# A change to a kernel

A Trainium2 kernel in raw Bass. Each change is traced through the code before it is run; then its result is given, and at the end why.

## The inputs

From the reference program:

~~~python
kernel_name = 'mk_sandwich_d1_jaxref_r4_ad9cb4'
~~~

The reference program's inputs, by name, type and shape:

~~~text
L0_attn_x: float32 [8, 1024, 256]
L0_attn_W_DQ: float32 [256, 64]
L0_attn_W_UQ: float32 [64, 256]
L0_attn_W_QR: float32 [64, 128]
L0_attn_W_DKV: float32 [256, 64]
L0_attn_W_UK: float32 [64, 256]
L0_attn_W_UV: float32 [64, 256]
L0_attn_W_KR: float32 [256, 8]
L0_attn_W_O: float32 [256, 256]
L0_ffn_integration_weight: float32 [256]
L0_ffn_mu: float32 [256]
L0_ffn_router_w1: float32 [256, 64]
L0_ffn_router_b1: float32 [64]
L0_ffn_router_w2: float32 [64, 8]
L0_ffn_router_b2: float32 [8]
L0_ffn_halt_w1: float32 [256, 64]
L0_ffn_halt_b1: float32 [64]
L0_ffn_halt_w2: float32 [64, 1]
L0_ffn_halt_b2: float32 [1]
L0_ffn_expert_w1: float32 [8, 512, 64]
L0_ffn_expert_b1: float32 [8, 64]
L0_ffn_expert_w2: float32 [8, 64, 768]
L0_ffn_expert_b2: float32 [8, 768]
L0_ffn_shared_w1: float32 [512, 64]
L0_ffn_shared_b1: float32 [64]
L0_ffn_shared_w2: float32 [64, 768]
L0_ffn_shared_b2: float32 [768]
L0_ffn_shared_weight: float32 []
L0_ffn_refine_w1: float32 [256, 512]
L0_ffn_refine_b1: float32 [512]
L0_ffn_refine_w2: float32 [512, 256]
L0_ffn_refine_b2: float32 [256]
~~~

## The kernel

This version passes the check below. Parts that the changes do not touch are left out, as marked.

~~~python
from contextlib import ExitStack
import numpy as np
import concourse.bass as bass
from concourse import mybir
F32 = mybir.dt.float32
F32R = mybir.dt.float32r
# ... lines 7 to 12 stand in the diff
BATCH, SEQ, D = 8, 1024, 256
TOKENS = BATCH * SEQ
TILES = SEQ // P
HEADS, HEAD, ROPE_DIM = 16, 16, 8
# ... lines 17 to 23 left out
BLOCK = 512
BT = BLOCK // P
EXPERTS, HIDDEN = 8, 64
MC = EXPERTS * HIDDEN // P
# ... lines 28 to 34 left out
    for name, shape, dt in tensors:
# ... lines 36 to 38 left out
class Late:
    WIDTH = 14592
    def __init__(self, nc, ctx):
        def sb(name, shape, dt=F32):
            return ctx.enter_context(nc.sbuf_tensor(name, shape, dt))
        self.start = -(-nc.sbuf_base // 32) * 32
        sb("late", [P, self.WIDTH + 8])
        shapes = (("w1", (2, 4, 5 * P)), ("w2", (2, FULL, G3)), ("w2y", (2, G3)), ("w2z", (2, G3)), ("ws2", (2, G3)), ("wr1", (2, 2, HIDDEN)))
        parts, end = place(nc, self.start, [(name, shape, F32R) for name, shape in shapes])
        self.w1, self.w2, self.w2y, self.w2z, self.ws2, self.wr1 = parts
        parts, _ = place(nc, self.start, [("raw_" + name, shape, F32) for name, shape in shapes])
        self.raw_w1, self.raw_w2, self.raw_w2y, self.raw_w2z, self.raw_ws2, self.raw_wr1 = parts
        assert end == self.start + 4 * self.WIDTH
        self.ident = sb("ident", [P, P])
        self.b1 = sb("b1", [P, 5])
        self.halt_w2 = sb("halt_w2", [P, 1])
        self.halt_b2 = sb("halt_b2", [P, 1])
        self.br1 = sb("br1", [HIDDEN, 1])
        self.wr2 = sb("wr2", [HIDDEN, EXPERTS])
        self.br2 = sb("br2", [P, EXPERTS])
        self.mu = sb("mu_all", [P, D])
        self.mu_col = sb("mu_col", [P, 2])
# ... lines 61 to 66 stand in the diff
    def loads(self, W, consts, tmp):
        out = []
        for c in range(4):
            rows, dst = slice(P * c, P * c + P), self.raw_w1[:, 1, c]
# ... lines 71 to 108 left out
def attention(nc, late, x_dram, consts_dram, w_dram, late_dram, x1_dram):
    dh, dr, heads = HEAD, ROPE_DIM, HEADS
    x_v = x_dram.rearrange("(b t p) d -> b p t d", p=P, t=TILES)
    x1_v = x1_dram.rearrange("(b t p) d -> b p t d", p=P, t=TILES)
# ... lines 113 to 116 left out
    BLOCKS = 3
# ... lines 118 to 121 left out
    STEPS = len(steps)
    ACCS = GROUPS * CHUNKS
    ALL_STEPS = BATCH * STEPS
# ... lines 125 to 134 left out
    job_at = {}
    for b in range(BATCH):
        for t, (kind, half, i) in PROJECTION.items():
# ... lines 138 to 147 stand in the diff
    with ExitStack() as ctx:
        def sb(name, shape, dt=F32):
            return ctx.enter_context(nc.sbuf_tensor(name, shape, dt))
        def sem(name):
            return ctx.enter_context(nc.semaphore(name))
# ... lines 153 to 158 stand in the diff
            ("rope_b", (512,), F32), ("kq_parts", (2, 2, 2, 512), F16), ("q_rope_parts", (2, 512), F16), ("cos", (SEQ,), F32),
            ("sin", (SEQ,), F32), ("w_latent", (2, 2, 128), F32R), ("w_kr", (2, 2, 40), F32R), ("w_qr", (2, 2, heads * dr), F32R),
# ... lines 161 to 168 left out
        k_rope_b = sb("k_rope_b", [dr, 512])
# ... lines 170 to 176 stand in the diff
        attn = sb("attn", [P, TILES, D])
        attn_t = sb("attn_t", [P, 2, 2, 512], F32R)
        x_res = sb("x_res", [P, 4, D])
        x_stats = sb("x_stats", [P, TILES, 6])
        y_stats = sb("y_stats", [P, 4, 6])
        moments = sb("moments", [P, 3, TILES])
        x_mean = sb("x_mean", [P, TILES])
        x_veps = sb("x_veps", [P, TILES])
        x_rstd = sb("x_rstd", [P, TILES])
        y_mean = sb("y_mean", [P, 4])
# ... lines 187 to 192 stand in the diff
        raw = probs[:].rearrange("p s u n -> p (s u n)")
# ... lines 194 to 202 left out
        weights_ready = sem("weights_ready")
        acc_cleared = sem("acc_cleared")
        x_loaded = sem("x_loaded")
        x_stats_ready = sem("x_stats_ready")
        x_rstd_ready = sem("x_rstd_ready")
        xn_ready = sem("xn_ready")
        job_done = sem("job_done")
        act_evac = sem("act_evac")
        dve_evac = sem("dve_evac")
# ... lines 212 to 220 left out
        pv_done = sem("pv_done")
# ... lines 222 to 227 left out
        sum_ready = sem("sum_ready")
        x_res_loaded = sem("x_res_loaded")
# ... lines 230 to 235 stand in the diff
        POOL_STEPS_HALF = 5
        @block.sync
        def _(sp):
            sp.dma_start(x_in[:], x_v[0]).then_inc(x_loaded, 16)
            sp.dma_start(ident[:], consts_dram["ident"]).then_inc(ident_in, 16)
# ... lines 241 to 265 left out
            def load_stacks(b, g):
# ... lines 267 to 274 left out
                for i, part in enumerate(K_ORDER):
                    row = i * (dh + dr) + dh
                    sp.dma_start(k_stack[row:row + dr, hs, :],
                                 k_rope_dram[b % 2, part].unsqueeze(1).to_broadcast([dr, 4, SEQ])).then_inc(stacked[g], 16)
                for i, part in enumerate(Q_ORDER):
                    row = i * (dh + dr) + dh
                    sp.dma_start(q_stack[row:row + dr, hs, :],
                                 q_rope_dram[b % 2, part, 32 * g:32 * g + 32, :].rearrange("(h r) n -> r h n", r=dr)).then_inc(stacked[g], 16)
            def load_residual(b, half):
                if (b, half) != (0, 0):
                    sp.wait_ge(sum_ready, 2 * b + half)
# ... lines 286 to 298 stand in the diff
                    sp.wait_ge(job_done, number[("XT", after, 1, 1)] + 1)
                    sp.dma_start(x_in[:], x_v[after + 1]).then_inc(x_loaded, 16)
                if 0 <= before:
                    store_rows(before, 1)
                if after < BATCH:
                    write_scratch(after, 1)
# ... lines 305 to 314 stand in the diff
            pool.memset(tri[:], exp_hi)
            pool.memset(half_neg[:], -0.5).then_inc(cleared, 1)
# ... lines 317 to 321 left out
            def then_wait(ins):
                steps_made[0] += 1
                ins.then_inc(pool_step, 1)
                pool.wait_ge(pool_step, steps_made[0])
            def k_rope(b, half):
# ... lines 327 to 330 left out
                pool.tensor_tensor(k_rope_parts[:, 1, :], k_rope_a[:], k_rope_parts[:, 0, :], ALU.subtract).then_inc(k_rope_read, 1)
            def q_rope(b, half):
                pool.wait_ge(dve_evac, dve_value[("QR", b, half, 1)])
                then_wait(pool.tensor_tensor(rope_a[:], rope_a[:], rope_b[:], ALU.add))
                then_wait(pool.tensor_copy(q_rope_parts[:, 0, :], rope_a[:]))
                then_wait(pool.tensor_tensor(q_rope_parts[:, 1, :], rope_a[:], q_rope_parts[:, 0, :], ALU.subtract))
                pool.sem_inc(q_rope_read, 1)
            def y_scale(b, half):
                pool.wait_ge(y_stats_ready, 2 * b + half + 1)
                pool.tensor_tensor(y_rstd[:], y_veps[:], half_neg[:, 0:4], ALU.pow).then_inc(y_rstd_ready, 1)
            def add_residual(b, half):
# ... lines 342 to 353 stand in the diff
                    k_rope(after, 0)
                if 0 <= before:
                    add_residual(before, 0)
# ... lines 357 to 376 left out
        def _(act):
            def read_out(job):
# ... lines 379 to 386 left out
                if kind == "LAT":
# ... lines 388 to 391 left out
                    dst, src = latent_t[64:128, 1], src[64:128]
                if kind in ("KH", "QH"):
                    if (b, half) != (0, 0):
                        act.wait_ge(scratch_written, 16 * SCRATCH_DMAS * (2 * b + half))
                    dst = kq_parts[:, 0 if kind == "KH" else 1, 0, i, :]
                if kind == "V":
                    if b >= 2:
                        act.wait_ge(pv_done, STEPS * (b - 1))
# ... lines 400 to 402 left out
                    dst = v[:, b % 2, t:t + 2, :, 0:dh]
                    src = src.rearrange("p (t h d) -> p t h d", t=2, d=dh)
                if kind == "OT":
                    if (b, half) != (0, 0):
                        pb, ph = (b, 0) if half else (b - 1, 1)
# ... lines 408 to 416 stand in the diff
                g, c, j = steps[s % STEPS]
                q0 = 128 * max(0, j - 4 * c)
                act.wait_ge(scores_ready, 2 * s + u + 1)
                if u == 0 and s >= PROB_SETS:
                    act.wait_ge(pv_done, s - PROB_SETS + 1)
                act.activation(probs[:, s % PROB_SETS, 2 * u:2 * u + 2, q0:512], psum[:, 2 * u:2 * u + 2, q0:512], ACT.Exp,
                               scale=exp_scale).then_inc(exp_done, 1)
            def copy_acc(gci):
                act.wait_ge(pv_done, last_tick(gci) + 1)
# ... lines 426 to 439 left out
        def _(dve):
# ... lines 441 to 462 left out
            def then_wait(ins):
                steps_made[0] += 1
                ins.then_inc(dve_step, 1)
                dve.wait_ge(dve_step, steps_made[0])
            def spread_of(stats, n, mean, veps):
                m = moments[:, :, 0:n]
                dve.tensor_tensor(m[:, 0], stats[:, :, 1], stats[:, :, 4], ALU.add)
                dve.tensor_tensor(m[:, 1], stats[:, :, 1], stats[:, :, 4], ALU.subtract)
                then_wait(dve.tensor_tensor(m[:, 2], stats[:, :, 2], stats[:, :, 5], ALU.add))
                dve.tensor_scalar(mean, m[:, 0], 0.5, None, ALU.mult)
                dve.tensor_scalar(m[:, 2], m[:, 2], 1.0 / D, EPS, ALU.mult, ALU.add)
                then_wait(dve.tensor_tensor(m[:, 1], m[:, 1], m[:, 1], ALU.mult))
                return dve.scalar_tensor_tensor(out=veps, in0=m[:, 1], scalar=0.25, in1=m[:, 2], op0=ALU.mult, op1=ALU.add)
# ... lines 476 to 488 left out
            def divide(gci):
                b, (g, c) = gci // ACCS, divmod(gci % ACCS, CHUNKS)
                dve.wait_ge(acc_turned, gci + 1)
                if b > 0 and g == 0:
                    dve.wait_ge(job_done, number[("OT", b - 1, c, 1)] + 1)
                turned = psum[:, ACC_BANK + gci % 2, :].rearrange("p (t u d) -> p t u d", t=4, u=4)
                then_wait(dve.reciprocal(recip[:, gci % 2], turned[:, :, :, dh]))
                dst = attn[:, 4 * c:4 * c + 4, 4 * g * dh:4 * (g + 1) * dh].rearrange("p t (u d) -> p t u d", d=dh)
                dve.tensor_tensor(dst, turned[:, :, :, 0:dh],
                                  recip[:, gci % 2].unsqueeze(3).to_broadcast([P, 4, 4, dh]),
                                  ALU.mult).then_inc(attn_ready, 1)
            def read_out(job):
# ... lines 501 to 506 stand in the diff
                        dve.wait_ge(k_rope_read, 2 * b + half)
                    dve.tensor_tensor(k_rope_a[:], src[0:dr], cos[0:dr, cols], ALU.mult)
                    dve.tensor_tensor(k_rope_b[:], src[32:32 + dr], sin[32:32 + dr, cols], ALU.mult).then_inc(dve_evac, 1)
                    return
                if kind == "QR":
                    dve.wait_ge(job_done, number[job] + 1)
                    if i == 0 and (b, half) != (0, 0):
                        dve.wait_ge(q_rope_read, 2 * b + half)
                    dst, table = ((rope_a, cos), (rope_b, sin))[i]
                    dve.tensor_tensor(dst[:], src, table[:, cols], ALU.mult).then_inc(dve_evac, 1)
# ... lines 517 to 531 left out
            def x_row_stats(b, tiles):
                dve.wait_ge(x_loaded, 16 * (b + 1))
                for t in tiles:
                    last = dve.bn_stats(x_stats[:, t, :], x_in[:, t, :])
                if t == TILES - 1:
                    then_wait(last)
            def x_moments(b):
                spread_of(x_stats, TILES, x_mean[:], x_veps[:]).then_inc(x_stats_ready, 1)
            def x_normalize(b, tiles):
                dve.wait_ge(x_rstd_ready, b + 1)
                for t in tiles:
                    last = dve.tensor_scalar(x_in[:, t, :], x_in[:, t, :], x_mean[:, t:t + 1], x_rstd[:, t:t + 1],
                                             ALU.subtract, ALU.mult)
                if t == TILES - 1:
                    last.then_inc(xn_ready, 1)
# ... lines 547 to 553 stand in the diff
                spread_of(y_stats, 4, y_mean[:], y_veps[:]).then_inc(y_stats_ready, 1)
# ... lines 555 to 562 stand in the diff
                raw_w1, raw_w2, raw_z, raw_s2, raw_r1 = late.raw_w1, late.raw_w2, late.raw_w2z, late.raw_ws2, late.raw_wr1
                bias_rows = ((0, slice(96, 96 + EXPERTS)), (1, slice(32, 32 + EXPERTS)))
                if step == 0:
                    dve.wait_ge(late_in, 16 * len(late_loads))
                    dve.tensor_scalar(late.halt_b2[:], late.halt_b2[:], 0.5, None, ALU.mult)
                    for r in (0, 64):
                        dve.tensor_copy(late.spread_w[r:r + EXPERTS], late_raw[r:r + EXPERTS].rearrange("p (i n) -> p i n", i=5))
                    last = dve.tensor_copy(w2y[:], late.raw_w2y[:])
                else:
                    dve.wait_ge(late.split, step)
                if step == 1:
                    last = dve.tensor_copy(w1[:, 0], raw_w1[:, 1])
                if step == 2:
                    last = dve.tensor_copy(w2[:, 0], raw_w2[:, 1])
                if step == 3:
                    dve.tensor_copy(wr1[:, 0], raw_r1[:, 1])
                    dve.tensor_copy(ws2[:, 0], raw_s2[:, 0])
                    for i, rows in bias_rows:
                        last = dve.tensor_copy(late_up[rows], raw_z[rows, i])
                if step == 4:
                    for i, rows in bias_rows:
                        dve.tensor_tensor(raw_z[rows, i], raw_z[rows, i], late_up[rows].bitcast(F32), ALU.subtract)
                    for i, rows in ((0, slice(0, 64)), (1, slice(64, 128))):
                        last = dve.tensor_tensor(raw_z[rows, i], raw_z[rows, i], w2y[rows, i].bitcast(F32), ALU.subtract)
                if step == 5:
                    dve.tensor_copy(late_up[96:97], raw_s2[96:97, 1])
                    last = dve.tensor_copy(w2z[:], raw_z[:])
# ... lines 590 to 595 stand in the diff
                    dve.tensor_tensor(wr1[:, 1], raw_r1[:, 1], wr1[:, 0].bitcast(F32), ALU.subtract)
                    last = dve.tensor_tensor(w1[:, 1, 2:4], raw_w1[:, 1, 2:4], w1[:, 0, 2:4].bitcast(F32), ALU.subtract)
                if step == 9:
# ... lines 599 to 610 stand in the diff
                if tick - 2 in job_at and job_at[tick - 2][0] in ON_DVE:
                    read_out(job_at[tick - 2])
                if 0 <= w - 1 < BATCH:
# ... lines 614 to 628 left out
        def _(pe):
# ... lines 630 to 637 left out
            def bank_free(job):
                if number[job] >= 2:
                    before = jobs[number[job] - 2]
                    if before[0] in ON_DVE:
                        pe.wait_ge(dve_evac, dve_value[before])
                    else:
                        pe.wait_ge(act_evac, act_value[before])
            def run(job):
# ... lines 646 to 668 left out
                if kind == "V":
                    for n in range(2):
                        rows = slice(128 * (2 * i + n), 128 * (2 * i + n) + 128)
# ... lines 672 to 678 left out
                if kind == "OR":
                    for n in range(2):
                        rows = slice(128 * (2 * i + n), 128 * (2 * i + n) + 128)
                        for k in range(2):
                            if n == 0:
                                pe.wait_ge(dve_evac, dve_value[("OT", b, half, k)])
# ... lines 685 to 690 stand in the diff
                if u == 0 and (c, j) == (0, 0):
# ... lines 692 to 718 left out
            for tick in TICKS:
                if 0 <= tick < ALL_STEPS:
                    scores(tick, 0)
                if 0 <= tick - PV_LAG < ALL_STEPS:
                    weigh(tick - PV_LAG)
                if 0 <= tick < ALL_STEPS:
                    scores(tick, 1)
# ... lines 726 to 740 stand in the diff
    def unit_of(n):
# ... lines 742 to 757 left out
        kind, k = beside(gi)
# ... lines 759 to 772 left out
    number = {job: n for n, job in enumerate(jobs)}
    def on_act(job):
        return job[0] in ("XT", "RT", "H", "LG", "HT") or job[0] == "SP" and job[3] % 2 == 0
    def on_dve(job):
        return job[0] in ("XT", "MT") or job[0] == "SP" and job[3] % 2 == 1
# ... lines 778 to 783 left out
    for job in hidden:
# ... lines 785 to 788 left out
    with ExitStack() as ctx:
        def sb(name, shape, dt=F32):
            return ctx.enter_context(nc.sbuf_tensor(name, shape, dt))
        def sem(name):
            return ctx.enter_context(nc.semaphore(name))
        psum = ctx.enter_context(nc.psum_tensor("psum_f", [P, 8, 512], F32))
        B_BANK, AG_BANK = 3, 5
        soft_psum = psum[:, B_BANK:B_BANK + 2, :].rearrange("p a n -> p (a n)")
        ident, w1, w2, w2y, w2z, ws2, wr1 = late.ident, late.w1, late.w2, late.w2y, late.w2z, late.ws2, late.wr1
# ... lines 798 to 807 stand in the diff
        hid = sb("hid", [P, 2, 2, 5, BLOCK], F32R)
        shid = sb("shid", [P, 2, 2, BLOCK], F32R)
# ... lines 810 to 813 left out
        terms = sb("terms", [P, SLOTS, 2, D])
        router_h = sb("router_h", [HIDDEN, BLOCK])
        onehot = sb("onehot", [P, BT, P])
# ... lines 817 to 831 left out
        split_step = sem("f_split_step")
# ... lines 833 to 839 stand in the diff
        xn_ready = sem("f_xn_ready")
        job_done = sem("f_job_done")
# ... lines 842 to 855 left out
        def bank(job):
            return psum[:, number[job] % 3, :]
        def job_ready(eng, job):
            eng.wait_ge(job_done, number[job] + 1)
# ... lines 860 to 866 left out
            return slice(P * t, P * t + P)
# ... lines 868 to 877 stand in the diff
                if k + XS < BLOCKS:
                    sp.wait_ge(xf_stored[k % XS], 16 * (k // XS + 1))
                    sp.dma_start(xs[:, k % XS], blk_v[k + XS]).then_inc(x_loaded[k % XS], 16)
            for q in range(XS):
                sp.wait_ge(xf_stored[q], 16 * len(range(q, BLOCKS, XS)))
        @block.gpsimd
        def _(pool):
            pool.memset(one_gelu[:], 0.0)
# ... lines 886 to 892 stand in the diff
                act_took(pool, job)
                up, low, g = hid[:, hid_set(k, it), 0], hid[:, hid_set(k, it), 1], gel[:, gel_turn[job] % GELS]
                if m == EDGE:
                    pool.tensor_tensor(low[0:64, 4], g[0:64], up[0:64, 0].bitcast(F32), ALU.subtract).then_inc(lower_made, 1)
                    pool.wait_ge(lower_made, lower_value[job] - 1)
                    pool.tensor_tensor(low[64:128, 0], g[64:128], up[64:128, 4].bitcast(F32), ALU.subtract).then_inc(lower_made, 1)
# ... lines 899 to 905 stand in the diff
            x_scale(1)
# ... lines 907 to 915 left out
        def _(act):
# ... lines 917 to 923 stand in the diff
                job_ready(act, job)
                if kind == "XT":
                    act.activation(ctx_t[:, 0, i], src, ACT.Copy, scale=-1.0 if i < 2 else 1.0).then_inc(act_read, 1)
                if kind == "RT":
                    act.activation(router_h[:], src[0:HIDDEN], ACT.Gelu, bias=br1[:]).then_inc(act_read, 1)
# ... lines 929 to 932 left out
                if kind == "HT":
                    act.activation(haltv[:, hid_set(k, it), 0], src[:, 0:BT], ACT.Tanh, bias=halt_b2[:], scale=0.5).then_inc(act_read, 1)
# ... lines 935 to 992 left out
        def _(dve):
            dve.wait_ge(late.split, late.SPLITS)
            split = [0]
            def after(ins):
# ... lines 997 to 1019 stand in the diff
                steps_made[0] += 1
# ... lines 1021 to 1027 stand in the diff
                dve.tensor_tensor(moments[:, 0], stats[:, :, 1], stats[:, :, 4], ALU.add)
                dve.tensor_tensor(moments[:, 1], stats[:, :, 1], stats[:, :, 4], ALU.subtract)
                then_wait(dve.tensor_tensor(moments[:, 2], stats[:, :, 2], stats[:, :, 5], ALU.add))
                dve.tensor_scalar(mean[:, k], moments[:, 0], 0.5, None, ALU.mult)
                dve.tensor_scalar(moments[:, 2], moments[:, 2], 1.0 / D, EPS, ALU.mult, ALU.add)
                then_wait(dve.tensor_tensor(moments[:, 1], moments[:, 1], moments[:, 1], ALU.mult))
# ... lines 1034 to 1040 stand in the diff
                then_wait(last)
                dve.tensor_tensor(xs[:, k % XS], mu[:].unsqueeze(1).to_broadcast([P, BT, D]), xs[:, k % XS],
                                  ALU.subtract).then_inc(xn_ready, 1)
            def x_lower(k, it, c):
                job = ("XT", k, it, c)
                act_took(dve, job)
                dve.scalar_tensor_tensor(out=ctx_t[:, 1, c], in0=bank(job), scalar=-1.0 if c < 2 else 1.0,
                                         in1=ctx_t[:, 0, c].bitcast(F32), op0=ALU.mult, op1=ALU.subtract).then_inc(dve_read, 1)
# ... lines 1049 to 1113 left out
            def integrate(n):
# ... lines 1115 to 1127 left out
                if it == 0:
                    then_wait(dve.tensor_tensor(q, sp_b, c.unsqueeze(2).to_broadcast([P, SLOTS, D]), ALU.mult))
                    then_wait(dve.scalar_tensor_tensor(out=r, in0=tg, scalar=1.0, in1=q, op0=ALU.add, op1=ALU.mult))
                    for s in (1, 2):
                        then_wait(dve.tensor_tensor(terms[:, 0], terms[:, 0], terms[:, s], ALU.add))
# ... lines 1133 to 1135 left out
                else:
# ... lines 1137 to 1140 left out
                    for s in range(SLOTS):
                        last = dve.scalar_tensor_tensor(out=z, in0=q[:, s], scalar=d[s], in1=z, op0=ALU.mult, op1=ALU.add)
# ... lines 1143 to 1153 stand in the diff
            mask_columns(0)
# ... lines 1155 to 1200 left out
                        coefficients(k, 1)
# ... lines 1202 to 1215 stand in the diff
            def from_x(job, w, cols, width, chunks):
                _, k, it, _ = job
# ... lines 1218 to 1227 left out
            def run(job):
                kind, k, it, i = job
                if kind == "H":
                    last = from_x(job, w1, slice(P * i, P * i + P), P, 4 if it else 2)
# ... lines 1232 to 1239 stand in the diff
                        if it == 1:
# ... lines 1241 to 1265 left out
            def second_layer(n, s):
                k, it, t = unit_of(n)
# ... lines 1268 to 1277 left out
                if n > 0:
                    pe.wait_ge(gate_read, SLOTS * (n - 1) + s + 1)
# ... lines 1280 to 1285 stand in the diff
                    last = both(shid[0:S_ROWS, hid_set(k, it), 1, tok], ws2[0:S_ROWS, 1], stop=True)
# ... lines 1287 to 1300 left out
            for item in order:
                if item[0] == "slot":
# ... lines 1303 to 1314 stand in the diff
        if k + 1 < BLOCKS:
            order += [("XT", k + 1, c) for c in range(2)]
# ... lines 1317 to 1320 left out
    number = {job: n for n, job in enumerate(order)}
    act_value = {job: n + 1 for n, job in enumerate([j for j in order if j[0] != "RF"])}
    dve_value = {job: n + 1 for n, job in enumerate([j for j in order if j[0] != "H"])}
    with ExitStack() as ctx:
        def sb(name, shape, dt=F32):
            return ctx.enter_context(nc.sbuf_tensor(name, shape, dt))
        def sem(name):
            return ctx.enter_context(nc.semaphore(name))
        psum = ctx.enter_context(nc.psum_tensor("psum_r", [P, 8, 512], F32))
        ident = late.ident
        mu_col = sb("mu_col_r", [P, 2])
# ... lines 1332 to 1336 left out
        half_neg = sb("half_neg_r", [P, BT])
        raw_f1 = sb("raw_f1", [P, 2, 2 * D])
        raw_f2 = sb("raw_f2", [P, MC, D])
        xf = sb("xf", [P, AHEAD, BT, D])
        x1 = sb("x1_r", [P, BUFS, BT, D])
        y = sb("y_r", [P, BUFS, BT, D])
        ctx_t = sb("ctx_r", [P, 2, 2, 2, BLOCK], F32R)
        hid = sb("hid_r", [P, 2, 2, MC, BLOCK], F32R)
# ... lines 1345 to 1347 left out
        y_mean = sb("y_mean_r", [P, 2, BT])
        y_veps = sb("y_veps_r", [P, 2, BT])
        y_rstd = sb("y_rstd_r", [P, 2, BT])
# ... lines 1351 to 1355 left out
        mu_part = sem("r_mu_part")
        weights_ready = sem("r_weights_ready")
# ... lines 1358 to 1360 left out
        job_done = sem("r_job_done")
# ... lines 1362 to 1367 left out
        stats_ready = sem("r_stats_ready")
        rstd_ready = sem("r_rstd_ready")
# ... lines 1370 to 1469 left out
            def after(ins):
                split[0] += 1
                ins.then_inc(split_step, 1)
                dve.wait_ge(split_step, split[0])
# ... lines 1474 to 1485 left out
            def then_wait(ins):
                steps_made[0] += 1
                ins.then_inc(dve_step, 1)
                dve.wait_ge(dve_step, steps_made[0])
# ... lines 1490 to 1492 left out
                    dve.scalar_tensor_tensor(out=ctx_t[:, k % 2, 1, c], in0=bank(("XT", k, c)), scalar=-1.0,
                                             in1=ctx_t[:, k % 2, 0, c].bitcast(F32), op0=ALU.mult, op1=ALU.subtract).then_inc(dve_read, 1)
# ... lines 1495 to 1531 left out
        def _(pe):
# ... lines 1533 to 1538 left out
            for job in order:
# ... lines 1540 to 1559 left out
                if kind == "RF":
                    pe.wait_ge(lower_made, MC * (k + 1))
                    for n in range(2):
                        t = 2 * i + n
                        rows = slice(P * t, P * t + P)
                        for m in range(MC):
                            up, low = hid[:, k % 2, 0, m, rows], hid[:, k % 2, 1, m, rows]
                            pe.matmul(out[:, D * n:D * n + D], up, wf2[:, 0, m], start=(m == 0), stop=False)
# ... lines 1568 to 1577 stand in the diff
    cos = np.repeat(np.cos(ang), 2, axis=0)
# ... lines 1579 to 1582 left out
def kernel(**inputs):
# ... lines 1584 to 1587 left out
    def given(name, a):
        arrays[name + "_dram"] = np.ascontiguousarray(a)
        return nc.dram_tensor(name + "_dram", arrays[name + "_dram"].shape, F32, kind="ExternalInput").ap()
# ... lines 1591 to 1599 left out
    consts = {"ident": given("ident", np.eye(P, dtype=np.float32)), "cos": given("cos", cos), "sin": given("sin", sin),
              "spread": given("spread", spread), "lower_no": given("lower_no", np.tril(np.ones((EXPERTS, EXPERTS), np.float32), -1))}
    x = given("x", np.asarray(inputs["L0_attn_x"]).reshape(TOKENS, D))
    attn_w, ffn_w = {}, {}
# ... lines 1604 to 1610 left out
    x1 = nc.dram_tensor("x1_scratch", (TOKENS, D), F32, kind="Internal").ap()
    xf = nc.dram_tensor("xf_scratch", (TOKENS, D), F32, kind="Internal").ap()
    out = nc.dram_tensor("out", (TOKENS, D), F32, kind="ExternalOutput").ap()
# ... lines 1614 to 1619 stand in the diff
~~~

## The check

Each version is built for the chip and then run in the instruction-level simulator with its race detector on. The run must end, and the outputs must be finite and agree with the reference within bounds. A version can fail by a data race, a semaphore race, a deadlock, NaN or inf, wrong values, a read of memory that it has not written, or a refusal by the build. The simulator fills memory that was never written with NaN and refuses most reads of bytes that still belong to an earlier tile. The race detector takes semaphore waits and drains, with what follows from them, as order. Queue order serves between TensorE's matmuls and transposes, except in the row-tile case below; on another engine it does not order a compute instruction's write after an earlier compute instruction's read, whatever the distance. It also counts as data races, when nothing orders them, two engines on one PSUM bank and 32-partition quadrant, reads included; two matmuls from different row tiles of one tiling mode into one bank and quadrant; and two Pool instructions in which different Q7 cores both read or both write the same 16 partitions, the cores being counted from each operand's start partition. A wait on an engine's compute instruction covers its earlier compute instructions. Most reads of SBUF or PSUM bytes last written under another tensor's name are refused, padding included.

## Change 1, to the kernel above

~~~diff
--- before.py
+++ after.py
@@ -7,6 +7,7 @@
 F16 = mybir.dt.float16
 BF16 = mybir.dt.bfloat16
 F8 = mybir.dt.float8e4
+I8 = mybir.dt.int8
 ALU = mybir.AluOpType
 ACT = mybir.ActivationFunctionType
 P = 128
@@ -61,6 +62,11 @@
         self.share = sb("share", [P, 4])
         self.spread_w = sb("spread_w", [P, 5, P], BF16)
         self.lower_no = sb("lower_no", [P, EXPERTS, EXPERTS])
+        self.row_scale = sb("row_scale", [P, 2, TOKENS // BLOCK, BT])
+        self.rows = -(-nc.sbuf_base // 32) * 32
+        self.x_first = nc.alloc_sbuf_tensor_at("x_first", [P, BT, D], F32, offset=self.rows)
+        self.y_last = nc.alloc_sbuf_tensor_at("y_last", [P, 4, D], F32, offset=self.rows + 4 * BT * D)
+        self.x_first_ready = ctx.enter_context(nc.semaphore("x_first_ready"))
         self.x1_stored = ctx.enter_context(nc.semaphore("x1_stored"))
         self.split = ctx.enter_context(nc.semaphore("late_split"))
     SPLITS = 10
@@ -138,10 +144,15 @@
             job_at[(b - 1) * STEPS + t] = (kind, b, half, i)
         for t, (kind, half, i) in OUTPUT.items():
             job_at[(b + 1) * STEPS + t] = (kind, b, half, i)
+    MEAN_TICK = (BATCH - 1) * STEPS + 36
+    MEAN_COLS = 6
+    job_at[MEAN_TICK + MEAN_COLS - 1] = ("MU", BATCH - 1, 0, 0)
+    SPLIT_TICK = MEAN_TICK + 1
+    X_FIRST_TICK = ALL_STEPS - 1
     jobs = [job_at[t] for t in sorted(job_at)]
     number = {job: n for n, job in enumerate(jobs)}
     ON_ACT = ("XT", "LAT", "KH", "QH", "V", "OT", "OR")
-    ON_DVE = ("XT", "LAT", "KR", "QR", "KH", "QH", "OT")
+    ON_DVE = ("XT", "LAT", "KR", "QR", "KH", "QH", "OT", "MU")
     act_value = {job: n + 1 for n, job in enumerate([job for job in jobs if job[0] in ON_ACT])}
     dve_value = {job: n + 1 for n, job in enumerate([job for job in jobs if job[0] in ON_DVE])}
     TICKS = range(-2 * STEPS, ALL_STEPS + STEPS)
@@ -153,6 +164,9 @@
         psum = ctx.enter_context(nc.psum_tensor("psum_a", [P, 8, 512], F32))
         ACC_BANK, WORK_BANK = 4, 6
         ident = late.ident
+        assert nc.sbuf_base <= late.rows
+        v = nc.alloc_sbuf_tensor_at("v", [P, 2, TILES, heads, dh + 1], F32, offset=late.rows)
+        sb("v_space", [P, late.rows - nc.sbuf_base + 4 * 2 * TILES * heads * (dh + 1)], I8)
         y = sb("y", [P, 4, D])
         early, end = place(nc, late.start, (
             ("x_in", (TILES, D), F32), ("xn_t", (2, 2, 512), F32R), ("latent_t", (2, 512), F32R), ("rope_a", (512,), F32),
@@ -170,7 +184,6 @@
         k_rope_parts = sb("k_rope_parts", [dr, 2, 512], F16)
         k_stack = sb("k_stack", [BLOCKS * (dh + dr), heads, SEQ], F16)
         q_stack = sb("q_stack", [BLOCKS * (dh + dr), heads, SEQ], F16)
-        v = sb("v", [P, 2, TILES, heads, dh + 1])
         probs = sb("probs", [P, PROB_SETS, 4, 512])
         acc_sb = sb("acc_sb", [P, 2, 512])
         recip = sb("recip", [P, 2, 4, 4])
@@ -187,6 +200,8 @@
         y_veps = sb("y_veps", [P, 4])
         y_rstd = sb("y_rstd", [P, 4])
         half_neg = sb("half_neg", [P, TILES])
+        def y_of(b, half):
+            return late.y_last if (b, half) == (BATCH - 1, 1) else y
         heads_dram = nc.dram_tensor("heads_scratch", (2, 2, 2, 2 * P, SEQ), F16, kind="Internal").ap()
         q_rope_dram = nc.dram_tensor("q_rope_scratch", (2, 2, P, SEQ), F16, kind="Internal").ap()
         k_rope_dram = nc.dram_tensor("k_rope_scratch", (2, 2, dr, SEQ), F16, kind="Internal").ap()
@@ -230,6 +245,9 @@
         x1_stored = late.x1_stored
         late_cleared = sem("late_cleared")
         late_in = sem("late_in")
+        x_first_in = sem("x_first_in")
+        x_first_stats = sem("x_first_stats")
+        x_first_rstd = sem("x_first_rstd")
         late_loads = late.loads(late_dram, consts_dram, late_raw)
         block = ctx.enter_context(nc.Block())
         N_WEIGHTS = 14
@@ -286,13 +304,19 @@
                 sp.dma_start(x_res[:], x_v[b][:, 4 * half:4 * half + 4, :]).then_inc(x_res_loaded, 16)
             def store_rows(b, half):
                 sp.wait_ge(sum_ready, 2 * b + half + 1)
-                sp.dma_start(x1_v[b][:, 4 * half:4 * half + 4, :], y[:]).then_inc(x1_stored, 16)
+                sp.dma_start(x1_v[b][:, 4 * half:4 * half + 4, :], y_of(b, half)[:]).then_inc(x1_stored, 16)
             for w in range(-1, BATCH + 1):
                 before, after = w - 1, w + 1
                 if 0 <= before:
                     load_residual(before, 0)
                     store_rows(before, 0)
                     load_residual(before, 1)
+                if w == BATCH - 1:
+                    sp.wait_ge(late_cleared, 1)
+                    for dst, src in late_loads:
+                        sp.dma_start(dst, src).then_inc(late_in, 16)
+                    sp.wait_ge(pv_done, STEPS * w)
+                    sp.dma_start(late.x_first[:], x1_dram.rearrange("(i t p) d -> i p t d", p=P, t=BT)[0]).then_inc(x_first_in, 16)
                 if after < BATCH:
                     write_scratch(after, 0)
                 if after + 1 < BATCH:
@@ -305,10 +329,6 @@
                     sp.wait_ge(scratch_written, 16 * SCRATCH_DMAS * 2 * (after + 1))
                     for g in range(GROUPS):
                         load_stacks(after, g)
-                if after == BATCH - 1:
-                    sp.wait_ge(late_cleared, 1)
-                    for dst, src in late_loads:
-                        sp.dma_start(dst, src).then_inc(late_in, 16)
         @block.gpsimd
         def _(pool):
             pool.memset(raw_kr, 0.0)
@@ -342,12 +362,16 @@
                 n = 2 * b + half + 1
                 pool.wait_ge(x_res_loaded, 16 * n)
                 pool.wait_ge(y_ready, n)
-                pool.tensor_tensor(y[:], y[:], x_res[:], ALU.add).then_inc(sum_ready, 1)
+                rows = y_of(b, half)
+                pool.tensor_tensor(rows[:], rows[:], x_res[:], ALU.add).then_inc(sum_ready, 1)
             def x_scale(b):
                 pool.wait_ge(x_stats_ready, b + 1)
                 pool.tensor_tensor(x_rstd[:], x_veps[:], half_neg[:], ALU.pow).then_inc(x_rstd_ready, 1)
             for w in range(-2, BATCH + 1):
                 before, after = w - 1, w + 1
+                if before == BATCH - 1:
+                    pool.wait_ge(x_first_stats, 1)
+                    pool.tensor_tensor(late.row_scale[:, 1, 0], x_veps[:, 0:BT], half_neg[:, 0:BT], ALU.pow).then_inc(x_first_rstd, 1)
                 if 0 <= before:
                     y_scale(before, 0)
                 if 0 <= after < BATCH:
@@ -408,9 +432,11 @@
                         act.wait_ge(job_done, number[("OR", pb, ph, 1)] + 1)
                     dst = attn_t[:, 0, i]
                 if kind == "OR":
-                    if (b, half) != (0, 0):
+                    if (b, half) == (BATCH - 1, 1):
+                        act.wait_ge(pv_done, STEPS * b)
+                    elif (b, half) != (0, 0):
                         act.wait_ge(x1_stored, 16 * (2 * b + half))
-                    dst = y[:, 2 * i:2 * i + 2, :]
+                    dst = y_of(b, half)[:, 2 * i:2 * i + 2, :]
                     src = src.rearrange("p (t n) -> p t n", t=2)
                 act.activation(dst, src, ACT.Copy).then_inc(act_evac, 1)
             def exponentials(s, u):
@@ -501,6 +527,12 @@
                 kind, b, half, i = job
                 src = psum[:, WORK_BANK + number[job] % 2, :]
                 cols = slice(512 * half, 512 * half + 512)
+                if kind == "MU":
+                    dve.wait_ge(late_in, 16 * len(late_loads))
+                    dve.wait_ge(job_done, number[job] + 1)
+                    dve.tensor_tensor(late.b1[:], late.b1[:], src[:, 0:5], ALU.add)
+                    dve.tensor_tensor(late.br1[:], late.br1[:], src[0:HIDDEN, 5:6], ALU.add).then_inc(dve_evac, 1)
+                    return
                 if kind == "KR":
                     dve.wait_ge(job_done, number[job] + 1)
                     if (b, half) != (0, 0):
@@ -547,7 +579,7 @@
             def y_row_stats(b, half, i):
                 dve.wait_ge(act_evac, act_value[("OR", b, half, i)])
                 for t in (2 * i, 2 * i + 1):
-                    last = dve.bn_stats(y_stats[:, t, :], y[:, t, :])
+                    last = dve.bn_stats(y_stats[:, t, :], y_of(b, half)[:, t, :])
                 if i == 1:
                     then_wait(last)
             def y_moments(b, half):
@@ -555,8 +587,8 @@
             def y_normalize(b, half):
                 dve.wait_ge(y_rstd_ready, 2 * b + half + 1)
                 for t in range(4):
-                    last = dve.tensor_scalar(y[:, t, :], y[:, t, :], y_mean[:, t:t + 1], y_rstd[:, t:t + 1],
-                                             ALU.subtract, ALU.mult)
+                    rows = y_of(b, half)[:, t, :]
+                    last = dve.tensor_scalar(rows, rows, y_mean[:, t:t + 1], y_rstd[:, t:t + 1], ALU.subtract, ALU.mult)
                 last.then_inc(y_ready, 1)
             def split_late(step):
                 w1, w2, w2y, w2z, ws2, wr1 = late.w1, late.w2, late.w2y, late.w2z, late.ws2, late.wr1
@@ -590,6 +622,8 @@
                 if step == 6:
                     dve.tensor_tensor(raw_s2[96:97, 1], raw_s2[96:97, 1], late_up[96:97].bitcast(F32), ALU.subtract)
                     last = dve.tensor_tensor(raw_s2[0:64, 1], raw_s2[0:64, 1], ws2[0:64, 0].bitcast(F32), ALU.subtract)
+                if step in (7, 8):
+                    dve.wait_ge(job_done, number["MU", BATCH - 1, 0, 0] + 1)
                 if step == 7:
                     last = dve.tensor_tensor(w1[:, 1, 0:2], raw_w1[:, 1, 0:2], w1[:, 0, 0:2].bitcast(F32), ALU.subtract)
                 if step == 8:
@@ -599,12 +633,30 @@
                     dve.tensor_copy(ws2[0:S_ROWS, 1], raw_s2[0:S_ROWS, 1])
                     last = dve.tensor_tensor(w2[:, 1], raw_w2[:, 1], w2[:, 0].bitcast(F32), ALU.subtract)
                 last.then_inc(late.split, 1)
+            def first_stats():
+                dve.wait_ge(x_first_in, 16)
+                for t in range(BT):
+                    last = dve.bn_stats(x_stats[:, t, :], late.x_first[:, t, :])
+                then_wait(last)
+                spread_of(x_stats[:, 0:BT], BT, late.row_scale[:, 0, 0], x_veps[:, 0:BT]).then_inc(x_first_stats, 1)
+            def first_normalize():
+                x = late.x_first
+                dve.wait_ge(x_first_rstd, 1)
+                for t in range(BT):
+                    last = dve.tensor_scalar(x[:, t, :], x[:, t, :], late.row_scale[:, 0, 0, t:t + 1], late.row_scale[:, 1, 0, t:t + 1],
+                                             ALU.subtract, ALU.mult)
+                then_wait(last)
+                dve.tensor_tensor(x[:], late.mu[:].unsqueeze(1).to_broadcast([P, BT, D]), x[:], ALU.subtract).then_inc(late.x_first_ready, 1)
             for tick in TICKS:
                 w, t = tick // STEPS, tick % STEPS
                 if 0 <= tick - 1 < ALL_STEPS:
                     clip(tick - 1)
-                if w == BATCH - 1 and 24 <= t < 24 + late.SPLITS:
-                    split_late(t - 24)
+                if tick == X_FIRST_TICK:
+                    first_stats()
+                if tick == X_FIRST_TICK + 3:
+                    first_normalize()
+                if SPLIT_TICK <= tick < SPLIT_TICK + late.SPLITS:
+                    split_late(tick - SPLIT_TICK)
                 for gci in range(ALL_ACCS):
                     if last_tick(gci) + PV_LAG + 3 == tick:
                         divide(gci)
@@ -685,6 +737,17 @@
                             last = product(bank[:, 256 * n:256 * n + 256], attn_t[:, 0, k, rows], attn_t[:, 1, k, rows],
                                            w_o[:, 0, k], w_o[:, 1, k], k == 0, k == 1)
                 last.then_inc(job_done, 1)
+            def mean_column(m):
+                job = ("MU", BATCH - 1, 0, 0)
+                bank = psum[:, WORK_BANK + number[job] % 2, :]
+                if m == 0:
+                    pe.wait_ge(late_in, 16 * len(late_loads))
+                    bank_free(job)
+                for c in range(2):
+                    w = late.raw_w1[:, 1, c, P * m:P * m + P] if m < 5 else late.raw_wr1[:, 1, c]
+                    last = pe.matmul(bank[0:w.shape[1], m:m + 1], w, late.mu_col[:, c:c + 1], start=(c == 0), stop=(c == 1))
+                if m == MEAN_COLS - 1:
+                    last.then_inc(job_done, 1)
             def scores(s, u):
                 b, (g, c, j) = s // STEPS, steps[s % STEPS]
                 q0 = 128 * max(0, j - 4 * c)
@@ -726,15 +789,17 @@
                 for gci in range(ALL_ACCS):
                     if last_tick(gci) + PV_LAG + 1 == tick:
                         turn(gci)
-                if tick in job_at:
+                if MEAN_TICK <= tick < MEAN_TICK + MEAN_COLS:
+                    mean_column(tick - MEAN_TICK)
+                elif tick in job_at:
                     run(job_at[tick])
-def mixture(nc, late, x1_dram, xf_dram, row_scale):
+def mixture(nc, late, x1_dram, xf_dram):
     blk_v = x1_dram.rearrange("(i t p) d -> i p t d", p=P, t=BT)
     xf_v = xf_dram.rearrange("(i t p) d -> i p t d", p=P, t=BT)
     BLOCKS = TOKENS // BLOCK
     SLOTS = 3
     XS, MASKS = 4, 3
-    mean, rstd = row_scale[:, 0], row_scale[:, 1]
+    mean, rstd = late.row_scale[:, 0], late.row_scale[:, 1]
     groups = [(0, 0)] + [g for k in range(BLOCKS - 1) for g in ((k + 1, 0), (k, 1))] + [(BLOCKS - 1, 1)]
     first_unit = {g: BT * i for i, g in enumerate(groups)}
     UNITS = BT * len(groups)
@@ -798,10 +863,12 @@
         b1, br1, wr2, br2 = late.b1, late.br1, late.wr2, late.br2
         halt_w2, halt_b2, mu, mu_col, share = late.halt_w2, late.halt_b2, late.mu, late.mu_col, late.share
         spread_w, lower_no = late.spread_w, late.lower_no
+        assert nc.sbuf_base <= late.rows
+        xs = nc.alloc_sbuf_tensor_at("xs", [P, XS, BT, D], F32, offset=late.rows)
+        sb("xs_space", [P, late.rows - nc.sbuf_base + 4 * XS * BT * D], I8)
         soft_b = sb("soft_b", [P, 2, SLOTS, D])
         half_neg = sb("half_neg_f", [P, BT])
         one_gelu = sb("one_gelu", [P, 2])
-        xs = sb("xs", [P, XS, BT, D])
         vs = sb("vs", [P, 2, BT, D])
         masks = sb("masks", [P, MASKS, 2, 5, BLOCK], F8)
         mask_cols = sb("mask_cols", [P, BLOCK], BF16)
@@ -833,7 +900,6 @@
         weights_ready = sem("f_weights_ready")
         share_tanh = sem("f_share_tanh")
         x_loaded = [sem(f"f_x_loaded{q}") for q in range(XS)]
-        mu_part = sem("f_mu_part")
         xf_stored = [sem(f"f_xf_stored{q}") for q in range(XS)]
         stats_ready = sem("f_stats_ready")
         rstd_ready = sem("f_rstd_ready")
@@ -868,10 +934,10 @@
         block = ctx.enter_context(nc.Block())
         @block.sync
         def _(sp):
-            sp.wait_ge(late.x1_stored, 16 * XS)
-            for k in range(XS):
+            for k in (2, 3, 1):
+                if k == 1:
+                    sp.wait_ge(late.x1_stored, 16 * BLOCKS)
                 sp.dma_start(xs[:, k], blk_v[k]).then_inc(x_loaded[k], 16)
-            sp.wait_ge(late.x1_stored, 16 * BLOCKS)
             for k in range(BLOCKS):
                 sp.wait_ge(unit_done, first_unit[k, 1] + BT)
                 sp.dma_start(xf_v[k], xs[:, k % XS]).then_inc(xf_stored[k % XS], 16)
@@ -886,7 +952,7 @@
             pool.memset(half_neg[:], -0.5).then_inc(cleared, 1)
             pool.wait_ge(cleared, 1)
             def x_scale(k):
-                pool.wait_ge(stats_ready, k + 1)
+                pool.wait_ge(stats_ready, k)
                 pool.tensor_tensor(rstd[:, k], veps[:], half_neg[:], ALU.pow).then_inc(rstd_ready, 1)
             def lower_parts(job):
                 _, k, it, m = job
@@ -899,7 +965,6 @@
                     pool.wait_ge(lower_made, lower_value[job])
                 else:
                     pool.tensor_tensor(low[:, 1 + m], g, up[:, 1 + m].bitcast(F32), ALU.subtract).then_inc(lower_made, 1)
-            x_scale(0)
             pool.wait_ge(weights_ready, 1)
             for m in (EDGE, *range(FULL)):
                 lower_parts(("H", 0, 0, m))
@@ -917,7 +982,6 @@
             act.wait_ge(cleared, 1)
             act.wait_ge(late.split, late.SPLITS)
             act.activation(share[:, 1:2], share[:, 0:1], ACT.Tanh, scale=0.5).then_inc(share_tanh, 1)
-            act.wait_ge(weights_ready, 1)
             def read_out(job):
                 kind, k, it, i = job
                 src = bank(job)
@@ -997,23 +1061,20 @@
                 split[0] += 1
                 ins.then_inc(split_step, 1)
                 dve.wait_ge(split_step, split[0])
-            dve.memset(onehot[:], 0.0)
-            after(dve.memset(terms[:], 0.0))
-            zeros = terms[:].rearrange("p s a n -> p (s a n)")[:, 0:BLOCK]
-            for q in range(2):
-                dve.tensor_scalar(shid[64:128, q, 1], zeros[64:128], 1.0, None, ALU.add)
-                dve.tensor_scalar(hid[64:128, q, 0, 0], zeros[64:128], 1.0, None, ALU.add)
-                dve.tensor_scalar(hid[0:64, q, 0, 4], zeros[0:64], 1.0, None, ALU.add)
             def first_values():
+                dve.memset(onehot[:], 0.0)
+                after(dve.memset(terms[:], 0.0))
+                zeros = terms[:].rearrange("p s a n -> p (s a n)")[:, 0:BLOCK]
+                for q in range(2):
+                    dve.tensor_scalar(shid[64:128, q, 1], zeros[64:128], 1.0, None, ALU.add)
+                    dve.tensor_scalar(hid[64:128, q, 0, 0], zeros[64:128], 1.0, None, ALU.add)
+                    dve.tensor_scalar(hid[0:64, q, 0, 4], zeros[0:64], 1.0, None, ALU.add)
                 dve.wait_ge(share_tanh, 1)
                 dve.tensor_scalar(share[:, 2:3], share[:, 1:2], -0.25, 0.25, ALU.mult, ALU.add)
                 dve.tensor_scalar(share[:, 3:4], share[:, 1:2], 0.25, -0.25, ALU.mult, ALU.add)
                 for q in range(2):
                     last = dve.tensor_scalar(alpha[:, q, :, 0], share[:, 1:2].to_broadcast([P, BT]), 0.5, 0.5, ALU.mult, ALU.add)
                 after(last)
-                dve.wait_ge(mu_part, 1)
-                dve.tensor_tensor(b1[:], b1[:], psum[:, 0, 0:5], ALU.add)
-                after(dve.tensor_tensor(br1[:], br1[:], psum[0:HIDDEN, 0, 5:6], ALU.add))
                 dve.sem_inc(weights_ready, 2)
             steps_made = [0]
             def then_wait(ins):
@@ -1021,7 +1082,7 @@
                 ins.then_inc(dve_step, 1)
                 dve.wait_ge(dve_step, steps_made[0])
             def x_row_stats(k):
-                dve.wait_ge(x_loaded[k % XS], 16 * (k // XS + 1))
+                dve.wait_ge(x_loaded[k % XS], 16 * (k // XS + (1 if k % XS else 0)))
                 for t in range(BT):
                     last = dve.bn_stats(stats[:, t, :], xs[:, k % XS, t, :])
                 then_wait(last)
@@ -1034,7 +1095,7 @@
                 dve.scalar_tensor_tensor(out=veps[:], in0=moments[:, 1], scalar=0.25, in1=moments[:, 2],
                                          op0=ALU.mult, op1=ALU.add).then_inc(stats_ready, 1)
             def x_normalize(k):
-                dve.wait_ge(rstd_ready, k + 1)
+                dve.wait_ge(rstd_ready, k)
                 for t in range(BT):
                     last = dve.tensor_scalar(xs[:, k % XS, t, :], xs[:, k % XS, t, :], mean[:, k, t:t + 1], rstd[:, k, t:t + 1],
                                              ALU.subtract, ALU.mult)
@@ -1143,11 +1204,9 @@
                         if s < SLOTS - 1:
                             then_wait(last)
                     last.then_inc(unit_done, 1)
-            x_row_stats(0)
-            first_values()
-            x_normalize(0)
             for c in range(2):
                 x_lower(0, 0, c)
+            first_values()
             x_row_stats(1)
             shared_lower(0, 0)
             route(0)
@@ -1202,14 +1261,6 @@
         @block.tensor
         def _(pe):
             pe.wait_ge(late.split, late.SPLITS)
-            for m in range(6):
-                for c in range(2):
-                    for part in range(2):
-                        w = w1[:, part, c, P * m:P * m + P] if m < 5 else wr1[:, part, c]
-                        last = pe.matmul(psum[0:w.shape[1], 0, m:m + 1], w.bitcast(F32), mu_col[:, c:c + 1],
-                                         start=(c == 0 and part == 0), stop=(c == 1 and part == 1))
-            last.then_inc(mu_part, 1)
-            pe.wait_ge(weights_ready, 1)
             def bank_free(job):
                 if number[job] >= 3:
                     bank_read(pe, jobs[number[job] - 3])
@@ -1232,8 +1283,10 @@
                 if kind == "RT":
                     last = from_x(job, wr1, slice(0, HIDDEN), HIDDEN, 2)
                 if kind == "XT":
-                    if it == 0:
-                        pe.wait_ge(xn_ready, k + 1)
+                    if it == 0 and k == 0:
+                        pe.wait_ge(late.x_first_ready, 1)
+                    if it == 0 and k > 0:
+                        pe.wait_ge(xn_ready, k)
                     bank_free(job)
                     src = xs[:, k % XS] if i < 2 else vs[:, k % 2]
                     for t in range(BT):
@@ -1280,6 +1333,8 @@
                     if s != 1:
                         pe.wait_ge(b_read, 2 * (n - 1) + s // 2 + 1)
                 if s == 0:
+                    if n == 0:
+                        pe.wait_ge(weights_ready, 1)
                     if t == 0:
                         pe.wait_ge(shared_lower_made, shared_turn[("H", k, it, SHARED)] + 1)
                     both(shid[:, hid_set(k, it), 0, tok], ws2[:, 0], start=True)
@@ -1303,12 +1358,12 @@
                     second_layer(*item[1:])
                 else:
                     run(item)
-def refine(nc, late, x1_dram, consts_dram, w_dram, xf_dram, row_scale, out_dram):
+def refine(nc, late, x1_dram, w_dram, xf_dram, out_dram):
     x1_v = x1_dram.rearrange("(i t p) d -> i p t d", p=P, t=BT)
     xf_v = xf_dram.rearrange("(i t p) d -> i p t d", p=P, t=BT)
     out_v = out_dram.rearrange("(i t p) d -> i p t d", p=P, t=BT)
     BLOCKS = TOKENS // BLOCK
-    mean, rstd = row_scale[:, 0], row_scale[:, 1]
+    mean, rstd = late.row_scale[:, 0], late.row_scale[:, 1]
     BUFS, AHEAD = 6, 4
     order = []
     for k in range(-1, BLOCKS + 1):
@@ -1568,10 +1623,6 @@
                             pe.matmul(out[:, D * n:D * n + D], up, wf2[:, 1, m], start=False, stop=False)
                             last = pe.matmul(out[:, D * n:D * n + D], low, wf2[:, 0, m], start=False, stop=(m == MC - 1))
                 last.then_inc(job_done, 1)
-def feed_forward(nc, late, x1_dram, consts_dram, w_dram, xf_dram, out_dram):
-    with nc.sbuf_tensor("row_scale", [P, 2, TOKENS // BLOCK, BT], F32) as row_scale:
-        mixture(nc, late, x1_dram, xf_dram, row_scale[:])
-        refine(nc, late, x1_dram, consts_dram, w_dram, xf_dram, row_scale[:], out_dram)
 def rope_tables():
     inv = np.float32(10000.0) ** (-np.arange(0, ROPE_DIM, 2, dtype=np.float32) / np.float32(ROPE_DIM))
     ang = np.arange(SEQ, dtype=np.float32)[None, :] * inv[:, None]
@@ -1614,6 +1665,7 @@
     with ExitStack() as ctx:
         late = Late(nc, ctx)
         attention(nc, late, x, consts, attn_w, ffn_w, x1)
-        feed_forward(nc, late, x1, consts, ffn_w, xf, out)
+        mixture(nc, late, x1, xf)
+        refine(nc, late, x1, ffn_w, xf, out)
     r = run(nc, [arrays], core_ids=[0])
     return r.results[0]["out"].reshape(BATCH, SEQ, D)
~~~

### Trace

1. The hunks in order.
- `I8` is added.
- `Late`: `row_scale` moves here. `x_first` [P,4,256] fp32 is placed at `rows`, `y_last` at `rows + 4096`. New semaphore `x_first_ready`.
- Job `MU` at `MEAN_TICK + 5`, added to `ON_DVE`. `SPLIT_TICK`, `X_FIRST_TICK`.
- `v` is placed at `late.rows`, reserved by `v_space`. `y_of` returns `y_last` for (7,1).
- Semaphores `x_first_in`, `x_first_stats`, `x_first_rstd`.
- SP: late loads move to `w == 7`, followed by the load of `x_first` from `x1_dram` block 0.
- Pool, ACT, DVE: `y_of` replaces `y`. Pool gains a pow into `row_scale[:,1,0]`.
- DVE: `MU` read-out, waits in split steps 7 and 8, `first_stats`, `first_normalize`.
- PE: `mean_column` into a work bank (6 or 7).
- `mixture`: `xs` placed at `late.rows`, slot 0 not loaded, counts lowered by one, `mu_part` and two `weights_ready` waits removed, `first_values` moved.
- `refine` signature changes, `feed_forward` is removed.

2. Layout from `rows`, per partition. `v` is 2 × 8 × 16 × 17 × 4 = 17408 bytes, parity 0 in bytes 0..8703. `x_first` takes 0..4095 and `y_last` 4096..8191, both inside parity 0. `xs` slot q is 4 × 256 × 4 = 4096 bytes, so slot 0 lies on `x_first` and slot 1 on `y_last`. Growth in `attention` is `row_scale`, 2 × 16 × 4 × 4 = 512 bytes, plus under 32 of alignment.

3. Is parity 0 of `v` free when overwritten? Its last user is batch 6. SP at `w = 7` waits `pv_done >= STEPS * 7`, which counts every weigh of batches 0..6, before the load. The ACT writes of `v` for batch 6 precede those weighs. ACT's `OR` for (7,1) waits `pv_done >= STEPS * b` with b = 7. Batch 7 uses parity 1, bytes 8704 onward. These waits close the overlap.

4. Is the DRAM source of the `x_first` load ordered after its writer? Rows 0..511 of `x1_dram` are written by `store_rows(0, 0)`, which increments `x1_stored`. The SP code has no wait on `x1_stored` before the load. The Trainium skill, "DMA: Bandwidth & Descriptors", states that one queue does not order two DMAs. A chain exists all the same: ACT's `OR` (0,1) waits `x1_stored >= 16`; `act_evac`, `y_stats_ready`, `y_ready` and `sum_ready` follow from it; `store_rows(6, 0)` makes SP wait `sum_ready >= 13` just before. The read is ordered.

5. The dropped ACT wait for (7,1). Formerly `x1_stored >= 240`; now store (7,0) and store (7,1) may both be in flight on `x1_stored`. Does any wait sit at 240 afterwards? The last ACT wait is (7,0) at 16 × 14 = 224, met by stores up to (6,1); store (7,0) follows that wait causally. `mixture` waits only `16 * BLOCKS` = 256, the full count. No intermediate value is ambiguous.

6. Late loads, SP against PE. At `w = 7` SP runs `load_residual(6,0)`, `store_rows(6,0)`, `load_residual(6,1)`, then the late loads. These need `OR` (6,0), which PE runs at tick `7 * STEPS + t` from `OUTPUT`. PE blocks on `late_in` at `7 * STEPS + 36`. `OUTPUT` is left out, so whether its half-0 ticks lie before 36, and whether ticks 36..41 are empty in `job_at` (the `elif` would skip a job there), is not decidable here.

7. `MU` against the splits. PE reads `raw_w1[:,1,c]` for c = 0, 1 and `raw_wr1[:,1]` after `late_in`. Steps 1 and 3 write part 0 and only read part 1. Steps 7 and 8 write `w1[:,1]` and `wr1[:,1]`, behind `job_done >= number[MU] + 1`. Step 7 runs at tick 44, after PE's increment at 41. Each column's `start=True` clears bits of the bank, not data, and each group of two closes before the next opens, as the Trainium skill, "PSUM — Partial Sum Buffer", allows. DVE reads out at tick 43 after both waits. `bank_free` of later jobs uses `dve_value[MU]`, which exists.

8. `first_stats` neighbours on DVE. It rewrites `x_stats`, `moments`, `x_veps`. Earlier readers are `x_moments(7)` and Pool's `x_scale(7)`, which DVE took through `x_rstd_ready`; many `then_wait` calls lie between. At `w = 8` Pool waits `x_first_stats`, issued at tick `ALL_STEPS - 1`, before `y_scale(7,0)` is needed. `first_normalize` waits `x_first_rstd`. No cycle shows.

9. Removed waits in `mixture`. PE and ACT no longer wait `weights_ready`; `b1` and `br1` are now written in `attention`, before split step 7 on DVE (read-out at 43, split increments after it), and both engines wait `late.split >= 10`. The constant rows of `shid` are covered by the new `n == 0` wait. Counts: `stats_ready` first rises for k = 1, so waits of `k` match. For k = 4, `x_loaded[0]` needs 16 × (1 + 0) = 16, its first load; k = 5 needs 32; k = 12 needs 48; k = 15 needs 64. All agree.

10. Who writes slot 0 of `xs` under the name `xs`? The SP loop is `for k in (2, 3, 1)`, so slot 0 gets no load. `x_normalize(0)` is removed from the DVE sequence. The bytes `rows .. rows + 4095` were last written by the `x_first` DMA and then by `first_normalize`, whose destination is `x[:]` with `x = late.x_first`, a tensor made by `alloc_sbuf_tensor_at("x_first", ...)`.

11. Who reads them first? The first group is (0,0). PE runs job ("XT", 0, 0, 0): it waits `late.x_first_ready`, then takes `src = xs[:, k % XS] if i < 2`, which is `xs[:, 0]`. That context line is unchanged by the diff, with no case for k = 0. `xs` comes from `alloc_sbuf_tensor_at("xs", ...)`, another name. The order is sound, but the check refuses most reads of bytes last written under another tensor's name. The in-place pair `raw_w1` / `w1` differs: there DVE rewrites each part under the new name before it is read under it. For `xs[:,0]` no such write precedes the read. Slot 1 is safe, being reloaded under `xs` after the wait for 256. Later reads of `xs[:,0]` (`integrate`, at `it == 0`) would meet the same bytes.

12. Weighing. The attention phase shows no certain fault in the printed lines; steps 3 to 5 close on quoted waits, and step 6 rests on a table left out, which could hide a hang. Step 11 is certain on every schedule once `mixture` starts: the first VectorE read of `xs[:, 0]`, in `integrate`, touches bytes last written as `x_first`. The forecast is a refused read of another tensor's data.

Verdict before the run: it reads memory that it has not written, or goes out of bounds (chance of passing: 17 in 100).

### Result

The version read memory that it had not written, or went out of bounds.

~~~text
RuntimeError: Attempt to read data for sbuf tensor xs_12712 (id: 76) accessed memory that's potentially conflicting with
  - x_first_61 (line 67, 
~~~

## Trying a fix

Step 11 found this fault. The refused tensor `xs_12712` is `xs` in `mixture`; `x_first_61` is the tensor that `first_normalize` wrote last. The message is cut after `line 67`. One tensor `xs`, made in `Late`, covers left-out readers too.

~~~diff
--- before.py
+++ after.py
@@ -65,5 +65,6 @@
         self.row_scale = sb("row_scale", [P, 2, TOKENS // BLOCK, BT])
         self.rows = -(-nc.sbuf_base // 32) * 32
-        self.x_first = nc.alloc_sbuf_tensor_at("x_first", [P, BT, D], F32, offset=self.rows)
+        self.xs = nc.alloc_sbuf_tensor_at("xs", [P, 4, BT, D], F32, offset=self.rows)
+        self.x_first = self.xs[:, 0]
         self.y_last = nc.alloc_sbuf_tensor_at("y_last", [P, 4, D], F32, offset=self.rows + 4 * BT * D)
         self.x_first_ready = ctx.enter_context(nc.semaphore("x_first_ready"))
@@ -865,5 +866,5 @@
         spread_w, lower_no = late.spread_w, late.lower_no
         assert nc.sbuf_base <= late.rows
-        xs = nc.alloc_sbuf_tensor_at("xs", [P, XS, BT, D], F32, offset=late.rows)
+        xs = late.xs
         sb("xs_space", [P, late.rows - nc.sbuf_base + 4 * XS * BT * D], I8)
         soft_b = sb("soft_b", [P, 2, SLOTS, D])
~~~

Slot 0 is loaded, normalized and read under one name, while slots 1 to 3 are still loaded under it before use. The 16384 bytes of `xs` fit the 17408 of `v`, and `xs_space` still reserves them. The overlap with `v` and `y_last` is older than the patch. The main risk is a second fault in `mixture` or `refine`, which the refusal kept from being reached. Chance of passing: 82 in 100.

The patched version passed the check.

The run confirms that one name for slot 0 satisfies the check, and that no further fault shows in `mixture` or `refine` in the simulator; the patched version was not run on a chip. The patch only quiets the check: addresses, waits and instructions stay the same. It gives up no overlap and no part of the change. `y_last` still shares bytes with slot 1, which is reloaded under `xs` before use.

## Why change 1 failed

The rule that decides the case is stated with the check: most reads of bytes last written under another tensor's name are refused, even where the order is sound. Before the change, `for k in range(XS)` loaded slot 0 under `xs`. By the code, the first TensorE read follows `pe.wait_ge(late.x_first_ready, 1)`, and both it and the VectorE reads in `integrate` would find the intended values, so only the checker objects; on a chip this is not run.

The trace in hindsight. Steps 10 and 11 decided it. Step 8's list of earlier readers is incomplete: `y_moments` also reads `moments`, through `spread_of`. Step 9's words that PE no longer waits `weights_ready` are true only of the wait at its start, since PE still waits for it in `second_layer` at `n == 0`, as the same step says later. Step 6 rested on the left-out `OUTPUT` table; the passing run of the patched version, which keeps those lines, settles that no hang arises there in the simulator. Step 9's claim that the `n == 0` wait covers the constant rows leaned on left-out lines, as did step 8's claim about `x_veps` readers; the patched version keeps all of them unchanged.

To carry over. When a change lays two tensors over the same bytes, check for every read of those bytes that the last write before it was made under the reader's tensor name. A view of one shared tensor satisfies this; a second allocation satisfies it only where the bytes are written again under its name before the read, as slots 1 to 3 are here.
